# A change to a kernel

A Trainium2 kernel in raw Bass. Each change is traced through the code before it is run; then its result is given, and at the end why.

## The inputs

From the reference program:

~~~python
kernel_name = 'mk_xattn_ffn_d2_seqx_r8_957b13'
~~~

The reference program's inputs, by name, type and shape:

~~~text
x: float32 [4, 256, 256]
ctx_1024: float32 [4, 256, 128]
fside_BxSx2_0: float32 [4, 256, 2]
L0_xattn_Wq: float32 [256, 256]
L0_xattn_Wkv: float32 [128, 512]
L0_xattn_Wout: float32 [256, 256]
L0_xattn_bout: float32 [256]
L0_ffn_router_weight: float32 [16, 256]
L0_ffn_e_bias: float32 [16]
L0_ffn_w_up: float32 [16, 256, 128]
L0_ffn_w_down: float32 [16, 128, 256]
L0_ffn_shared_up: float32 [256, 512]
L0_ffn_shared_down: float32 [512, 256]
L1_xattn_Wq: float32 [256, 256]
L1_xattn_bq: float32 [256]
L1_xattn_Wk: float32 [128, 256]
L1_xattn_bk: float32 [256]
L1_xattn_Wv: float32 [128, 256]
L1_xattn_bv: float32 [256]
L1_xattn_Wkv_dca: float32 [128, 512]
L1_xattn_bkv_dca: float32 [512]
L1_xattn_qn_w: float32 [16]
L1_xattn_qn_b: float32 [16]
L1_xattn_kn_w: float32 [16]
L1_xattn_kn_b: float32 [16]
L1_xattn_kn_dca_w: float32 [16]
L1_xattn_kn_dca_b: float32 [16]
L1_xattn_Wo: float32 [256, 256]
L1_xattn_bo: float32 [256]
L1_ffn_gate_w: float32 [60, 256]
L1_ffn_shared_gate_w: float32 [1, 256]
L1_ffn_w13: float32 [60, 352, 256]
L1_ffn_w2: float32 [60, 256, 176]
L1_ffn_se_gate_up_w: float32 [1408, 256]
L1_ffn_se_down_w: float32 [256, 704]
~~~

## The kernel

This version passes the check below. Parts that the changes do not touch are left out, as marked.

~~~python
from contextlib import ExitStack
import numpy as np
import concourse.bass as bass
from concourse import mybir
from concourse.alu_op_type import AluOpType as ALU
ACT = mybir.ActivationFunctionType
F32 = mybir.dt.float32
BF16 = mybir.dt.bfloat16
U32 = mybir.dt.uint32
AX_X = mybir.AxisListType.X
P = 128
D = 256
KD = D // P
B = 4
S = 256
T = B * S
NT = T // P
QT = S // P
# ... lines 19 to 21 left out
Q_ROWS = (slice(0, 3), slice(3, 6, 2), slice(4, 5))
K_ROWS = (slice(2, 5), slice(0, 6, 5), slice(1, 2))
# ... lines 24 to 27 left out
def bcast(ap, axis, n):
    a = ap.unsqueeze(axis)
    shape = list(a.shape)
    shape[axis] = n
    return a.broadcast_to(shape)
# ... lines 33 to 47 left out
L0 = Layer("l0", 32, 1, float(1.0 / np.sqrt(np.float32(8))))
L1 = Layer("l1", 16, 2, 0.25)
class Chain:
    def __init__(self, eng, sem, base=0):
        self.eng, self.sem, self.base, self.n = eng, sem, base, 0
    def link(self, ins):
        self.n += 1
        ins.then_inc(self.sem, 1)
        self.eng.wait_ge(self.sem, self.base + self.n)
class Mem:
    def __init__(self, nc, ctx):
        self.nc, self.ctx = nc, ctx
        self.stage_sems, self.old_sems = [], []
    def sb(self, name, shape, dt=F32, ctx=None):
        return (ctx or self.ctx).enter_context(self.nc.sbuf_tensor(name, shape, dt))
    def sem(self, name, ctx=None):
        s = (ctx or self.ctx).enter_context(self.nc.semaphore(name))
        if ctx is not None:
            self.stage_sems.append(s)
        return s
# ... lines 68 to 71 left out
def rsqrt_vector(nc, dve, chain, var, eps, work, root_in, root_out, turn=1):
# ... lines 73 to 77 left out
    chain.link(nc.vector.tensor_tensor(t, y, y, ALU.mult))
    chain.link(nc.vector.tensor_tensor(r, t, v, ALU.mult))
    chain.link(nc.vector.tensor_scalar(t, r, -0.5, 1.5, ALU.mult, ALU.add))
    chain.link(nc.vector.tensor_tensor(r, y, t, ALU.mult))
def layernorm_vector(nc, dve, chain, m, eps, root_in, root_out, xn_ready):
# ... lines 83 to 89 left out
    for i in range(NT):
        nc.vector.tensor_scalar(m.xn[:, i, :], m.xs[:, i, :], m.mv[:, i, 0:1], m.rstd[:, 2, i:i + 1],
                                ALU.subtract, ALU.mult).then_inc(xn_ready, 1)
# ... lines 93 to 114 left out
SPLITS = [(src, half, th) for src in ("k", "q") for th in range(2) for half in range(KD)]
# ... lines 116 to 120 left out
def split_tensor(nc, pe, m, s, tiles_ready, parts_taken):
    src, half, th = SPLITS[s]
# ... lines 123 to 126 left out
    for j in range(4):
        ins = nc.tensor.transpose(m.ps[:, SPLIT_BANKS[s % SB], j * P:(j + 1) * P],
                                  tile[:, 4 * th + j, half * P:(half + 1) * P], m.ident[:])
    return ins
def split_writes(sp, m, stacks, s, part_dma):
    src, half, th = SPLITS[s]
    for part, rows in enumerate(Q_ROWS if src == "q" else K_ROWS):
        dst = stacks[src][half * P:(half + 1) * P, rows, th * SW:(th + 1) * SW]
        sp.dma_start(dst, bcast(m.part[:, s % SB, part, :], 1, dst.shape[1])
                     ).then_inc(part_dma[s % SB], 16)
def prep_l0(nc, m, io):
    lay = L0
    with ExitStack() as ctx:
        def sem(n):
            return m.sem("p0_" + n, ctx)
# ... lines 142 to 207 left out
        def _(dve):
            chain = Chain(dve, step)
            dve.wait_ge(ld_pos, 16)
            for f, freq in enumerate((1.0, 10000.0 ** -0.5)):
                for k, phase in enumerate((0.0, np.pi / 2)):
                    ins = nc.vector.tensor_scalar(ang[:, k, :, f::2], pos[:], float(np.float32(freq)),
                                                  float(phase), ALU.mult, ALU.add)
            chain.link(ins)
            chain.link(nc.vector.tensor_scalar(turns[:], ang[:], float(0.5 / np.pi), ROUNDER, ALU.mult, ALU.add))
            chain.link(nc.vector.tensor_scalar(trig[:], turns[:], ROUNDER, float(-2 * np.pi), ALU.subtract, ALU.mult))
# ... lines 218 to 223 left out
            for n in range(2 * NT):
# ... lines 225 to 232 left out
                for k in range(2):
                    w = trig[:, k, i, :]
                    wb = w.unsqueeze(1).unsqueeze(3).broadcast_to([P, 32, 4, 2])
                    ins = nc.vector.tensor_tensor(rot[:, n % 2, k, :].rearrange("p (h a e) -> p h a e", h=32, a=4),
                                                  src, wb, ALU.mult)
# ... lines 238 to 309 left out
PROBS = 4
# ... lines 311 to 314 left out
def load_unit(sp, m, lay, qs, ks, loaded, u, b):
# ... lines 316 to 320 left out
    for dst, src in ((qs, "q"), (ks, "k")):
        for k, row in enumerate(tiles):
            dims = (g * G + k * GT) * hd
            stack = m.stacks[lay.name][src][dims:dims + GT * hd, :, bt * S:(bt + 1) * S]
            sp.dma_start(dst[row:row + lay.rows, b, :, :], stack.rearrange("(h d) j t -> (d j) h t", d=hd)
                         ).then_inc(loaded[b], 16)
def load_ones(pool, m, io, lay, ks):
    for b in range(UNIT_BUFS[lay.name]):
        for k in range(lay.row_tiles):
            row = k * P // 2
            pool.dma_start(ks[row + lay.rows:row + lay.krows, b, :, :],
                           io[lay.name + "_ones"][:, 0:G // lay.row_tiles, :]).then_inc(m.ones_ld[lay.name], 16)
def attention(nc, m, lay, io):
# ... lines 334 to 337 left out
    CT = 4 // SH
# ... lines 339 to 346 left out
    with ExitStack() as ctx:
        def sem(n):
            return m.sem(lay.name + "a_" + n, ctx)
# ... lines 350 to 354 left out
        prob = m.sb(lay.name + "_prob", [P, PROBS, 2, QT, S], ctx=ctx)
# ... lines 356 to 359 left out
        zero_row = m.rest[0:1, 0, 0:2 * S]
# ... lines 361 to 376 left out
        def _(sp):
            def shift_rows(u, b):
                sp.wait_ge(negT_ready, u + 1)
                for k, row in enumerate(tiles):
                    for r in range(2 * SH):
                        sp.dma_start(qs[row + R + r:row + R + r + 1, b, :, :],
# ... lines 383 to 393 left out
        def _(pool):
            nc.gpsimd.memset(zero_row, 0.0).then_inc(zero_row_set, 1)
            if lay is L1:
                load_ones(pool, m, io, lay, ks)
            def normalise(c):
# ... lines 399 to 404 left out
                for q in range(QT):
                    dst = m.attn[:, bt * QT + q, col:col + HG * hd]
                    weight = bcast(rec[:, c % 2, q, :], 2, hd)
# ... lines 408 to 415 left out
                    ins = nc.gpsimd.tensor_tensor(out, src, weight, ALU.mult)
                ins.then_inc(weighted, 1)
                if SH == 2:
                    pool.wait_ge(weighted, c + 1)
                    parts = ctxv[:, c % 2, :, :, :].rearrange("p q (n s) e -> p q n s e", s=SH)
                    dst = m.attn[:, bt * QT:(bt + 1) * QT, col + c % 2 * CT * hd:col + (c % 2 + 1) * CT * hd]
                    nc.gpsimd.tensor_tensor(dst.rearrange("p q (n e) -> p q n e", e=hd),
                                            parts[:, :, :, 0, :], parts[:, :, :, 1, :], ALU.add)
# ... lines 424 to 427 left out
        def _(pe):
            turned = [0]
            maxed = [0]
            def scores(n):
# ... lines 432 to 438 left out
                for qt in range(QT):
                    for k in range(2):
                        _, row, col = lay.place(i, k)
                        ins = nc.tensor.matmul(ps[:, score_bank(n) + k, qt * S:(qt + 1) * S],
                                               qs[row:row + R, u % NBUF, col, qt * P:(qt + 1) * P],
                                               ks[row:row + R, u % NBUF, col, :], start=True, stop=True)
# ... lines 445 to 458 left out
            def shifted_scores(n):
# ... lines 460 to 465 left out
                for kt in range(QT):
                    for k in range(2):
                        _, row, col = lay.place(i, k)
                        ins = nc.tensor.matmul(ps[:, 2 + 2 * (n % 2) + k, kt * S:(kt + 1) * S],
                                               ks[row:row + lay.krows, b, col, kt * P:(kt + 1) * P],
                                               qs[row:row + lay.krows, b, col, :], start=True, stop=True)
                ins.then_inc(t_ps, 1)
            def values(c):
# ... lines 474 to 476 left out
                for kt in range(QT):
                    for j in range(CT):
                        n, k = CT // 2 * c + j % (CT // 2), j // (CT // 2)
                        head = n // UP % GR * G + lay.place(n % UP, k)[0]
                        row = j * P // CT
                        ins = nc.tensor.matmul(ps[row:row + W, 6, (c % 2) * S:(c % 2 + 1) * S],
                                               v[:, n // UP // GR * QT + kt, head, :], prob[:, n % PROBS, k, kt, :],
# ... lines 484 to 498 left out
            nc.tensor.matmul(ps[:, 6, :], m.ones_row[:], zero_row, start=True, stop=True)
# ... lines 500 to 516 left out
        def _(dve):
            m.clear_sems(dve)
            chain = Chain(dve, step)
            def maxima(n):
                u, i = n // UP, n % UP
                first, second = (lay.place(i, k)[0] for k in range(2))
                dve.wait_ge(s_ps, n + 1)
                pair = ps[:, score_bank(n):score_bank(n) + 2, :].rearrange("p k (q t) -> p k q t", q=QT)
                for s, (lo, hi) in enumerate(cuts):
                    ins = nc.vector.reduce_max(
                        mx[:, u % 2, :, s, first:second + 1:second - first].rearrange("p q k -> p k q"),
                        pair[:, :, :, lo:hi], AX_X)
                ins.then_inc(s_max, 1)
            def negated(u):
# ... lines 531 to 533 left out
                chain.link(nc.vector.tensor_scalar(neg[:, u % 2, :, :, 0, :], mx[:, u % 2, :, :, :],
                                                   -1.0, None, ALU.mult))
                for q in range(QT):
                    ins = nc.vector.scalar_tensor_tensor(neg[:, u % 2, q, :, 1, :], mx[:, u % 2, q, :, :], -1.0,
                                                         neg[:, u % 2, q, :, 0, :], ALU.mult, ALU.subtract)
# ... lines 539 to 559 left out
        def _(act):
# ... lines 561 to 566 left out
            def exponentials(n):
# ... lines 568 to 570 left out
                nc.scalar.activation(prob[:, n % PROBS, :, :, :].rearrange("p h k q -> p (h k q)"),
# ... lines 572 to 594 left out
def attention_output(nc, m, name, w_dram, b_dram, v_bias=None):
    with ExitStack() as ctx:
        def sem(n):
            return m.sem(name + n, ctx)
        w = m.sb(name + "w", [P, KD, D], ctx=ctx)
        b = m.sb(name + "b", [P, D], ctx=ctx)
        ld, bias_ld, bias_added = (sem(n) for n in ("ld", "bias_ld", "bias_added"))
# ... lines 602 to 604 left out
        def _(sp):
            sp.dma_start(w[:], w_dram.rearrange("(c p) n -> p c n", p=P)).then_inc(ld, 16)
            sp.dma_start(b[:], b_dram.partition_broadcast(P)).then_inc(bias_ld, 16)
        @block.tensor
        def _(pe):
            for i in range(NT + 1):
# ... lines 611 to 614 left out
                if i == 1:
                    pe.wait_ge(ld, 16)
# ... lines 617 to 630 left out
        def _(dve):
            dve.wait_ge(bias_ld, 16)
            nc.vector.tensor_tensor(m.xs[:], m.xs[:], bcast(b[:], 1, NT), ALU.add).then_inc(bias_added, 1)
# ... lines 634 to 650 left out
GRP, GSZ = 4, 4
def route_l0(nc, m, io):
    with ExitStack() as ctx:
        def sem(n):
            return m.sem("r0_" + n, ctx)
        def sb(n, shape, dt=F32):
            return m.sb("r0_" + n, [P] + shape, dt, ctx)
        rw, bias, iota = sb("rw", [KD, E0]), sb("bias", [E0]), sb("iota", [E0])
# ... lines 659 to 663 left out
        rank, masked = sb("rank", [NT, GRP]), sb("masked", [NT, E0])
        top8, idx8, idxf = sb("top8", [NT, 8]), sb("idx8", [NT, 8], U32), sb("idxf", [NT, 8])
        hot, den = sb("hot", [2, NT, E0]), sb("den", [NT])
        ld, step, root_in, root_out, xn_ready, xt_ps, xt_ready, logit_ps, score_ready = (sem(n) for n in (
            "ld", "step", "root_in", "root_out", "xn_ready", "xt_ps", "xt_ready", "logit_ps", "score_ready"))
        block = ctx.enter_context(nc.Block())
        @block.sync
        def _(sp):
            sp.dma_start(rw[:], io["L0_router_T"].rearrange("(c p) n -> p c n", p=P)).then_inc(ld, 16)
            sp.dma_start(bias[:], io["L0_ffn_e_bias"].partition_broadcast(P)).then_inc(ld, 16)
            sp.dma_start(iota[:], io["iota"][0:E0].partition_broadcast(P)).then_inc(ld, 16)
            sp.dma_start(later[:], io["later"].partition_broadcast(P)).then_inc(ld, 16)
# ... lines 676 to 678 left out
        def _(pe):
            pe.wait_ge(ld, 64)
# ... lines 681 to 691 left out
        def _(dve):
# ... lines 693 to 696 left out
            dve.wait_ge(ld, 64)
            dve.wait_ge(score_ready, 1)
            link(v.tensor_tensor(biased[:], score[:], bcast(bias[:], 1, NT), ALU.add))
# ... lines 700 to 708 left out
            mine, other = bcast(gs, 3, GRP), bcast(gs, 2, GRP)
            v.tensor_tensor(more[:], other, mine, ALU.is_gt)
            link(v.tensor_tensor(same[:], other, mine, ALU.is_equal))
            same_earlier = hot[:, 0, :, :].rearrange("p i (g h) -> p i g h", g=GRP)
            link(v.tensor_tensor(same_earlier, same[:], bcast(later[:], 1, NT), ALU.mult))
            link(v.tensor_tensor(same[:], more[:], same_earlier, ALU.add))
            link(v.tensor_reduce(rank[:], same[:], AX_X, ALU.add))
            link(v.tensor_scalar(gsum[:].rearrange("p (i g) -> p i g", g=GRP), rank[:], 1.5, None, ALU.is_lt))
            link(v.tensor_tensor(hot[:, 0, :, :].rearrange("p i (g h) -> p (i g) h", g=GRP),
                                 biased[:].rearrange("p i (g h) -> p (i g) h", g=GRP),
                                 bcast(gsum[:], 2, GSZ), ALU.mult))
            link(v.tensor_scalar(masked[:], hot[:, 0, :, :], 0.0, None, ALU.add))
            top_indices(nc, link, masked, top8, idx8, idxf)
            for j in range(2):
                ins = v.tensor_tensor(hot[:, j, :, :], bcast(iota[:], 1, NT), bcast(idxf[:, :, j], 2, E0), ALU.is_equal)
            link(ins)
            link(v.tensor_tensor(masked[:], hot[:, 0, :, :], hot[:, 1, :, :], ALU.add))
            link(v.tensor_tensor(biased[:], masked[:], score[:], ALU.mult))
            link(v.tensor_reduce(den[:], biased[:], AX_X, ALU.add))
            link(v.tensor_scalar(m.rstd[:, 0, :], den[:], 1e-20, None, ALU.add))
            link(v.reciprocal(den[:], m.rstd[:, 0, :]))
            v.tensor_tensor(m.comb[:, :, 0:E0], biased[:], bcast(den[:], 2, E0), ALU.mult)
# ... lines 731 to 748 left out
def load_expert_l0(sp, m, io, e, j):
    sp.dma_start(m.f0_up[:, j, :, :], io["L0_up"][bass.ds(e, 1), :, :].rearrange("a (c p) n -> p (a c) n", p=P)
                 ).then_inc(m.f0_loaded[j], 16)
    sp.dma_start(m.f0_down[:, j, :], io["L0_down"][bass.ds(e, 1), :, :].rearrange("a p n -> p (a n)")
                 ).then_inc(m.f0_loaded[j], 16)
def experts_l0(nc, m, io):
    with ExitStack() as ctx:
        def sem(n):
            return m.sem("f0_" + n, ctx)
# ... lines 758 to 761 left out
        up_ps, relu_done, hid_done, down_ps, added = (sem(n) for n in (
            "up_ps", "relu_done", "hid_done", "down_ps", "added"))
# ... lines 764 to 775 left out
        def _(pe):
            def hidden(n, slot, half, loads, first):
                if half == 0:
                    pe.wait_ge(loaded[slot], 32 * loads)
                if not first:
                    pe.wait_ge(relu_done, n - 1)
                for c in range(KD):
                    ins = nc.tensor.matmul(m.ps[:, half, :], up[:, slot, c, :], m.xT[:, c, half * HT:(half + 1) * HT],
                                           start=(c == 0), stop=(c == KD - 1))
                ins.then_inc(up_ps, 1)
            def outputs(n, slot, half, first):
                pe.wait_ge(hid_done, n + 1)
                for t in range(4):
                    if not first:
                        pe.wait_ge(added, 4 * n + t - 3)
                    nc.tensor.matmul(m.ps[:, 2 + t, 0:D], hid[:, half, t * P:(t + 1) * P], down[:, slot, :],
                                     start=True, stop=True).then_inc(down_ps, 1)
            hidden(0, 0, 0, 1, True)
            def body(g, first, last):
                for k in range(4):
                    n = 4 * g + k
                    if not (last and k == 3):
                        hidden(n + 1, ((k + 1) // 2) % 2, (k + 1) % 2, g + 1 + (k == 3), first and k == 0)
                    outputs(n, k // 2, k % 2, first and k == 0)
            rounds(pe, NG, body)
        @block.scalar
        def _(act):
            def body(g, first, last):
                for k in range(4):
                    n = 4 * g + k
                    act.wait_ge(up_ps, n + 1)
                    if not (first and k < 2):
                        act.wait_ge(hid_done, n - 1)
# ... lines 809 to 811 left out
        def _(pool):
            def body(g, first, last):
                for k in range(4):
                    n = 4 * g + k
                    pool.wait_ge(relu_done, n + 1)
                    if not (first and k < 2):
                        pool.wait_ge(down_ps, 4 * (n - 1))
                    nc.gpsimd.tensor_tensor(hid[:, k % 2, :], relu[:, k % 2, :], relu[:, k % 2, :], ALU.mult
                                            ).then_inc(hid_done, 1)
            rounds(pool, NG, body)
        @block.vector
        def _(dve):
            def body(g, first, last):
                for k in range(4):
                    for t in range(4):
                        i = 4 * (k % 2) + t
                        dve.wait_ge(down_ps, 16 * g + 4 * k + t + 1)
                        nc.vector.scalar_tensor_tensor(
                            m.xs[:, i, :], m.ps[:, 2 + t, 0:D], m.comb[:, i, bass.ds(2 * g + k // 2, 1)], m.xs[:, i, :],
                            ALU.mult, ALU.add).then_inc(added, 1)
# ... lines 832 to 834 left out
HH = NT // 2 * L1.heads
# ... lines 836 to 839 left out
def split1_tensor(nc, pe, m, tile, s, scaled):
    _, half, th = SPLITS[s]
    pe.wait_ge(scaled, th + 1)
    for j in range(4):
        ins = nc.tensor.transpose(m.ps[:, SPLIT_BANKS[s % SB], j * P:(j + 1) * P],
                                  tile[:, 4 * th + j, half * P:(half + 1) * P], m.ident[:])
    return ins
def split1_high(nc, m, s):
    for lo, hi, which in key_groups(s in K_SPLITS):
# ... lines 849 to 853 left out
def split1_rest(nc, m, s):
    for lo, hi, which in key_groups(s in K_SPLITS):
        ins = nc.vector.scalar_tensor_tensor(by_batch(m.rest[:, s % SB, :])[:, :, lo:hi],
                                             by_batch(m.ps[:, SPLIT_BANKS[s % SB], :])[:, :, lo:hi],
                                             m.norm_T[:, NORM_W[which]:NORM_W[which] + 1],
                                             by_batch(m.part[:, s % SB, 0, :])[:, :, lo:hi], ALU.mult, ALU.subtract)
    return ins
def split1_mid(nc, m, s):
    for lo, hi, which in key_groups(s in K_SPLITS):
# ... lines 863 to 867 left out
    for lo, hi, which in key_groups(s in K_SPLITS):
# ... lines 869 to 873 left out
def centre_heads(nc, link, rows, sums):
    n = rows.shape[1] * L1.heads
    split = rows.rearrange("p a (h e) -> p (a h) e", h=L1.heads)
    link(nc.vector.tensor_reduce(sums[:, 0:n], split, AX_X, ALU.add))
    link(nc.vector.tensor_scalar(sums[:, 0:n], sums[:, 0:n], 1.0 / L1.hd, None, ALU.mult))
    return nc.vector.tensor_tensor(split, split, bcast(sums[:, 0:n], 2, L1.hd), ALU.subtract)
# ... lines 880 to 890 left out
def prep_kv1(nc, m, io):
    lay, H, hd = L1, L1.heads, L1.hd
    kc = m.attn
    with ExitStack() as ctx:
        def sem(n):
            return m.sem("pk_" + n, ctx)
        def sb(n, shape):
            return m.sb("pk_" + n, [P] + shape, F32, ctx)
# ... lines 899 to 942 left out
        def _(dve):
# ... lines 944 to 949 left out
            def sum_squares(n):
                dve.wait_ge(squared, n + 1)
                v.tensor_reduce(hvar[:, n, :], sq[:, n % 2, :].rearrange("p (h e) -> p h e", h=H), AX_X, ALU.add
# ... lines 953 to 960 left out
            link(v.tensor_scalar(hwork[:, 0, :], hvar[:].rearrange("p i h -> p (i h)"), 1.0 / hd, 1e-6, ALU.mult, ALU.add))
            rsqrt_vector(nc, dve, chain, hwork[:, 0, :], None, [hwork[:, j, :] for j in range(4)], root_in, root_out)
            for th in range(2):
                tiles = kc[:, 4 * th:4 * th + 4, :].rearrange("p i (h e) -> p (i h) e", h=H)
                v.tensor_tensor(tiles, tiles, bcast(hwork[:, 2, th * HH:(th + 1) * HH], 2, hd), ALU.mult
# ... lines 966 to 1022 left out
def prep_q1(nc, m, io):
    lay, H, hd = L1, L1.heads, L1.hd
    with ExitStack() as ctx:
        def sem(n):
            return m.sem("pq_" + n, ctx)
        def sb(n, shape):
            return m.sb("pq_" + n, [P] + shape, F32, ctx)
# ... lines 1030 to 1062 left out
        def _(dve):
# ... lines 1064 to 1066 left out
            def sum_squares(n):
                dve.wait_ge(squared, n + 1)
                v.tensor_reduce(hvar[:, n, :], sq[:, n % 2, :].rearrange("p (h e) -> p h e", h=H), AX_X, ALU.add
                                ).then_inc(summed, 1)
            def scale_half(th):
                own = slice(th * HH, (th + 1) * HH)
                dve.wait_ge(summed, 4 * th + 4)
                link(v.tensor_scalar(hwork[:, 0, own], hvar[:, 4 * th:4 * th + 4, :].rearrange("p i h -> p (i h)"),
                                     1.0 / hd, 1e-6, ALU.mult, ALU.add))
                rsqrt_vector(nc, dve, chain, hwork[:, 0, own], None, [hwork[:, j, own] for j in range(4)],
                             hroot_in, hroot_out, th + 1)
                tiles = m.q_tm[:, 4 * th:4 * th + 4, :].rearrange("p i (h e) -> p (i h) e", h=H)
                v.tensor_tensor(tiles, tiles, bcast(hwork[:, 2, own], 2, hd), ALU.mult).then_inc(scaled, 1)
# ... lines 1080 to 1101 left out
        def _(act):
# ... lines 1103 to 1108 left out
            def roots(th):
                own = slice(th * HH, (th + 1) * HH)
                act.wait_ge(hroot_in, th + 1)
                nc.scalar.activation(hwork[:, 1, own], hwork[:, 3, own], ACT.Sqrt).then_inc(hroot_out, 1)
# ... lines 1113 to 1135 left out
            mid(2)
            mid(3)
E1, I1, TOP1 = 60, 176, 4
SH1 = 704 // I1
HC = I1 // 2
ROUND = 12
OVER = -(-(T * TOP1 // P) // ROUND) * ROUND
BLOCKS = E1 + OVER
FURTHER = OVER // ROUND
EARLY = 12
RING = 24
# ... lines 1147 to 1152 stand in the diff
def ring_loads(b):
    q, counts = b // 2, 0
    for p in range(q % (RING // 2), q + 1, RING // 2):
        counts += 32 if 2 * p < E1 else 64
    return counts
def load_weights(eng, m, io, b):
    w13, w2, s = ring_slot(m, b)
    sem = m.ew_loaded[b % RING // 2]
    eng.dma_start(w13[:, s:s + 2, :, :], io["L1_w13"][b:b + 2, :, :].rearrange("a (c p) n -> p a c n", p=P)
                  ).then_inc(sem, 16)
    eng.dma_start(w2[:, s:s + 2, :, :], io["L1_w2"][b:b + 2, :, :].rearrange("a (c p) n -> p a c n", p=HC)
                  ).then_inc(sem, 16)
def load_further(sp, m, io, b):
    for a in (b, b + 1):
        w13, w2, s = ring_slot(m, a)
        o = a - E1
        e = sp.value_load(m.over[0:1, 1 + o:2 + o], min_val=0, max_val=E1 - 1)
# ... lines 1170 to 1183 stand in the diff
            return m.sem("r1_" + n, ctx)
        def sb(n, shape, dt=F32, parts=P):
            return m.sb("r1_" + n, [parts] + shape, dt, ctx)
        NC = E1 + 1
        gw, iota = sb("gw", [KD, NC]), m.iota
        logit, prob = sb("logit", [NT, NC]), sb("prob", [NT, E1])
        top, total = sb("top", [NT]), sb("total", [NT])
        topw, idx8, idxf = sb("topw", [NT, 8]), sb("idx8", [NT, 8], U32), sb("idxf", [NT, 8])
        hot = sb("hot", [TOP1, NT, E1])
# ... lines 1193 to 1215 stand in the diff
        ps = m.ps
        block = ctx.enter_context(nc.Block())
        @block.sync
        def _(sp):
            sp.dma_start(gw[:], io["L1_gates_T"].rearrange("(c p) n -> p c n", p=P)).then_inc(ld, 16)
            sp.dma_start(m.iota[:], io["iota"].partition_broadcast(P)).then_inc(ld, 16)
            sp.dma_start(upper[:], io["upper"]).then_inc(ld, 16)
            sp.dma_start(dest[:], io["dest"]).then_inc(ld, 16)
            sp.dma_start(empty[:], io["empty"].partition_broadcast(P)).then_inc(ld, 16)
            for e in range(SH1):
                sp.dma_start(sw13[:, e, :, :], io["L1_shared_w13"][e].rearrange("(c p) n -> p c n", p=P)
                             ).then_inc(sw_loaded[e], 16)
# ... lines 1228 to 1234 stand in the diff
                             ).then_inc(m.x_sent, 16)
            for q in range(PAIRS, RING // 2):
                load_weights(sp, m, io, 2 * q)
        @block.tensor
        def _(pe):
            def gate_up(k):
                i, e = k // SH1, k % SH1
                if i == 0:
                    pe.wait_ge(sw_loaded[e], 32)
                if k >= 2:
                    pe.wait_ge(silu_done, k - 1)
# ... lines 1246 to 1248 left out
                ins.then_inc(gu_ps, 1)
            def turn_hid(k):
                pe.wait_ge(hid_done, k + 1)
                if k >= 2:
                    pe.wait_ge(ht_done, k - 1)
# ... lines 1254 to 1256 left out
                ins.then_inc(ht_ps, 1)
            def outputs(k):
                i, e = k // SH1, k % SH1
                pe.wait_ge(ht_done, k + 1)
                if e == 0 and i >= 2:
                    pe.wait_ge(y_copied, i - 1)
# ... lines 1263 to 1265 left out
                ins.then_inc(y_ps, 1)
            def ranks():
                pe.wait_ge(mask_ready, 1)
                for i in range(NT):
                    for j in range(i + 1):
                        nc.tensor.matmul(ps[:, 7, i * E1:(i + 1) * E1], (upper_bf if j == i else ones_bf)[:],
                                         mask_bf[:, j, :], start=(j == 0), stop=(j == i))
                for j in range(NT):
                    ins = nc.tensor.matmul(ps[:, 6, 0:E1], ones_bf[:], mask_bf[:, j, :],
                                           start=(j == 0), stop=(j == NT - 1))
                ins.then_inc(rank_ps, 1)
            def table(i):
                pe.wait_ge(blk_ready, i + 1)
                for j in range(TOP1):
# ... lines 1280 to 1292 stand in the diff
            gate_up(0)
            gate_up(1)
            turn_hid(0)
            for k in range(STEPS):
                if k + 2 < STEPS:
                    gate_up(k + 2)
                if k + 1 < STEPS:
                    turn_hid(k + 1)
                outputs(k)
                if k == MASK_STEP:
                    ranks()
                if TABLE_STEP <= k < TABLE_STEP + NT:
                    table(k - TABLE_STEP)
        @block.scalar
        def _(act):
            def silu(k):
                act.wait_ge(gu_ps, k + 1)
                if k >= 2:
                    act.wait_ge(hid_done, k - 1)
                nc.scalar.activation(act_g[:, k % 2, :], ps[:, k % 2, 0:I1], ACT.Silu)
                nc.scalar.copy(lin[:, k % 2, :], ps[:, k % 2, I1:2 * I1]).then_inc(silu_done, 1)
            def shared_tile(i):
# ... lines 1315 to 1320 stand in the diff
                                     ).then_inc(y_copied, 1)
            layernorm_scalar(nc, act, m, root_in, root_out)
            for i in range(NT):
                act.wait_ge(xt_ps, i + 1)
                transposed_copy(nc, m, i, 4 + i % 2, m.xT).then_inc(xt_ready, 1)
            act.wait_ge(logit_ready, 1)
            nc.scalar.activation(m.gate[:], logit[:, :, E1], ACT.Sigmoid).then_inc(gate_ready, 1)
            act.wait_ge(exp_in, 1)
            nc.scalar.activation(hot[:, 1, :, :], hot[:, 0, :, :], ACT.Exp).then_inc(exp_out, 1)
            silu(0)
            silu(1)
            for k in range(STEPS):
                act.wait_ge(ht_ps, k + 1)
                if k >= 2:
                    act.wait_ge(y_ps, k - 1)
                nc.scalar.copy(hidT[:, k % 2, :], ps[0:HC, 2 + k % 2, 0:2 * P]).then_inc(ht_done, 1)
                if k + 2 < STEPS:
                    silu(k + 2)
                if k % SH1 == 0 and k >= SH1:
                    shared_tile(k // SH1 - 1)
            shared_tile(NT - 1)
        @block.gpsimd
        def _(pool):
            def multiply(k):
                pool.wait_ge(silu_done, k + 1)
                if k >= 2:
                    pool.wait_ge(ht_ps, k - 1)
                nc.gpsimd.tensor_tensor(hid[:, k % 2, :], act_g[:, k % 2, :], lin[:, k % 2, :], ALU.mult
                                        ).then_inc(hid_done, 1)
# ... lines 1350 to 1356 stand in the diff
                if k + 2 < STEPS:
# ... lines 1358 to 1363 stand in the diff
            chain = Chain(dve, step)
            link, v = chain.link, nc.vector
            layernorm_vector(nc, dve, chain, m, 1e-5, root_in, root_out, xn_ready)
            dve.wait_ge(ld, 80)
            v.tensor_copy(upper_bf[:], upper[:])
            v.memset(ones_bf[:], 1.0)
            v.memset(ones_e[:], 1.0)
            v.tensor_scalar(marks[:], iota[:, 1:1 + NT], float(P), None, ALU.mult)
            dve.wait_ge(logit_ps, 1)
            v.tensor_copy(logit[:].rearrange("p i e -> p (i e)"), ps[:, 6, 0:NT * NC]).then_inc(logit_ready, 1)
            dve.wait_ge(logit_ready, 1)
            lg = logit[:, :, 0:E1]
            link(v.tensor_reduce(top[:], lg, AX_X, ALU.max))
            v.tensor_tensor(hot[:, 0, :, :], lg, bcast(top[:], 2, E1), ALU.subtract).then_inc(exp_in, 1)
            dve.wait_ge(exp_out, 1)
            link(v.tensor_reduce(total[:], hot[:, 1, :, :], AX_X, ALU.add))
            link(v.reciprocal(top[:], total[:]))
            link(v.tensor_tensor(prob[:], hot[:, 1, :, :], bcast(top[:], 2, E1), ALU.mult))
            top_indices(nc, link, prob, topw, idx8, idxf)
            for j in range(TOP1):
# ... lines 1384 to 1392 stand in the diff
            link(v.tensor_tensor(many, bcast(count[:], 2, NT - 1), bcast(marks[:, 0:NT - 1], 1, E1), ALU.is_gt))
            link(v.tensor_reduce(extra[:], many, AX_X, ALU.add))
            link(v.tensor_tensor_scan(incl[:], ones_e[:], extra[:], 0.0, ALU.mult, ALU.add))
            link(v.tensor_tensor(count[:], incl[:], extra[:], ALU.subtract))
            link(v.tensor_tensor(extra[:], count[:], iota[:, 0:E1], ALU.subtract))
# ... lines 1398 to 1407 stand in the diff
            link(v.tensor_scalar(blk[:], turn[:], ROUNDER, None, ALU.subtract))
            v.tensor_tensor(value[:], dest[:], blk[:], ALU.subtract)
            v.scalar_tensor_tensor(low[:], blk[:], float(-P), picked[:], ALU.mult, ALU.add).then_inc(slot_ready, 1)
            dve.wait_ge(slot_ready, 1)
            for i in range(NT):
                if i >= 2:
                    dve.wait_ge(table_ps, i - 1)
                v.tensor_tensor(at_low[:, i % 2, :, :], bcast(iota[:], 1, TOP1), bcast(low[:, :, i], 2, P), ALU.is_equal)
                for j in range(TOP1):
                    for a, val in enumerate((value[:, j, i:i + 1], topw[:, i, j:j + 1])):
# ... lines 1418 to 1440 stand in the diff
        block = ctx.enter_context(nc.Block())
        ps = m.ps
        def all_rounds(eng, run):
            blocks = eng.value_load(m.over[0:1, 0:1], min_val=0, max_val=OVER)
            run(0, E1)
            for r in range(FURTHER):
                with eng.If(blocks > r * ROUND):
                    run(E1 + r * ROUND, E1 + (r + 1) * ROUND)
        @block.sync
        def _(sp):
            def loads(first, last):
                for b in range(max(first, RING), last, 2):
                    sp.wait_ge(y_ps, b - RING + 2)
                    if b < E1:
                        load_weights(sp, m, io, b)
                    else:
                        load_further(sp, m, io, b)
            all_rounds(sp, loads)
        @block.gpsimd
        def _(pool):
# ... lines 1461 to 1475 stand in the diff
                        fetch(b + FETCH)
# ... lines 1477 to 1483 stand in the diff
            def turn_x(b):
                pe.wait_ge(x_loaded[b % XBUF], 16 * (b // XBUF + 1))
                if b >= 2:
                    pe.wait_ge(xt_done, b - 1)
                for c in range(KD):
                    ins = nc.tensor.transpose(ps[:, 6 + b % 2, c * P:(c + 1) * P], xg[:, b % XBUF, c * P:(c + 1) * P],
                                              m.ident[:])
                ins.then_inc(xt_ps, 1)
            def gate_up(b):
                w13, _, s = ring_slot(m, b)
                if b % 2 == 0:
                    pe.wait_ge(m.ew_loaded[b % RING // 2], ring_loads(b))
                pe.wait_ge(xt_done, b + 1)
                if b >= 2:
                    pe.wait_ge(hid_done, b - 1)
# ... lines 1499 to 1501 left out
                ins.then_inc(gu_ps, 1)
            def turn_hid(b):
                pe.wait_ge(hid_done, b + 1)
                if b >= 2:
                    pe.wait_ge(ht_done, b - 1)
# ... lines 1507 to 1509 left out
                ins.then_inc(ht_ps, 1)
            def outputs(b):
                _, w2, s = ring_slot(m, b)
                pe.wait_ge(ht_done, b + 1)
# ... lines 1514 to 1518 left out
                ins.then_inc(y_ps, 1)
            def run(first, last):
                for b in range(first, first + 3):
                    turn_x(b)
                gate_up(first)
                gate_up(first + 1)
                turn_hid(first)
                for b in range(first, last):
# ... lines 1527 to 1535 left out
        def _(act):
            def copy_x(b):
                act.wait_ge(xt_ps, b + 1)
                if b >= 4:
                    act.wait_ge(gu_ps, b - 3)
                nc.scalar.copy(xgT[:, b % 4, :], ps[:, 6 + b % 2, 0:D]).then_inc(xt_done, 1)
            def silu(b):
                act.wait_ge(gu_ps, b + 1)
                if b >= 2:
                    act.wait_ge(hid_done, b - 1)
                nc.scalar.activation(act_g[:, b % 2, :], ps[:, b % 2, 0:I1], ACT.Silu).then_inc(silu_done, 1)
            def run(first, last):
                for b in range(first, first + 3):
                    copy_x(b)
                silu(first)
                silu(first + 1)
                for b in range(first, last):
                    act.wait_ge(ht_ps, b + 1)
                    if b >= 2:
                        act.wait_ge(y_ps, b - 1)
                    nc.scalar.copy(hidT[:, b % 2, :], ps[0:HC, 2 + b % 2, 0:2 * P]).then_inc(ht_done, 1)
# ... lines 1557 to 1562 left out
        def _(dve):
            def multiply(b):
                dve.wait_ge(silu_done, b + 1)
                if b >= 2:
                    dve.wait_ge(ht_ps, b - 1)
                nc.vector.tensor_tensor(hid[:, b % 2, :], act_g[:, b % 2, :], ps[:, b % 2, I1:2 * I1], ALU.mult
                                        ).then_inc(hid_done, 1)
            m.clear_sems(dve)
            def run(first, last):
                multiply(first)
                multiply(first + 1)
                for b in range(first, last):
                    if b + 2 < last:
                        multiply(b + 2)
                    dve.wait_ge(y_ps, b + 1)
                    if b >= YBUF:
                        dve.wait_ge(y_sent[b % YBUF], 16 * (b // YBUF))
                    nc.vector.tensor_scalar(yb[:, b % YBUF, :], ps[:, 4 + b % 2, 0:D], m.row_w[:, b:b + 1], None,
                                            ALU.mult).then_inc(y_done, 1)
            all_rounds(dve, run)
def combine_and_store(nc, m, out):
    with ExitStack() as ctx:
        def sem(n):
            return m.sem("cs_" + n, ctx)
        yt = m.sb("cs_yt", [P, NT, TOP1, D], ctx=ctx)
# ... lines 1588 to 1590 left out
        tiles = m.y_rows[0:ROWS, :].rearrange("(j i p) d -> i p j d", i=NT, p=P)
# ... lines 1592 to 1614 left out
def build(nc, io, out):
    with ExitStack() as ctx:
# ... lines 1617 to 1631 left out
        m.x_sent, m.stored = m.sem("x_sent"), m.sem("stored")
# ... lines 1633 to 1635 left out
        m.row, m.row_w = m.sb("row", [P, BLOCKS], U32), m.sb("row_w", [P, BLOCKS])
        m.over = m.sb("over", [1, 1 + OVER], U32)
        m.x_rows = nc.dram_tensor("x_rows", [ROWS + BLOCKS, D], F32, kind="Internal").ap()
        m.y_rows = nc.dram_tensor("y_rows", [ROWS + BLOCKS, D], F32, kind="Internal").ap()
# ... lines 1640 to 1642 left out
        with ExitStack() as scope:
            m.ctxT = m.sb("ctxT_sb", [CD, T], ctx=scope)
            m.k_tm = m.sb("k_tm", [P, NT, D], ctx=scope)
            m.q_tm = m.sb("q_tm", [P, NT, D], ctx=scope)
            m.attn = m.sb("attn", [P, NT, D], ctx=scope)
            m.rest = m.sb("rest", [P, SB, SW], ctx=scope)
            m.part = m.sb("part", [P, SB, 3, SW], BF16, ctx=scope)
            m.v1 = m.sb("v1", [P, NT, L1.heads, L1.vw], ctx=scope)
            m.norm_T, m.vb_T = m.sb("norm_T", [P, 6], ctx=scope), m.sb("vb_T", [P, KD], ctx=scope)
# ... lines 1652 to 1667 left out
                m.old_sems, m.stage_sems = m.stage_sems, []
                with ExitStack() as layer:
                    m.f0_up = m.sb("f0_up", [P, 2, KD, I0], ctx=layer)
                    m.f0_down = m.sb("f0_down", [P, 2, D], ctx=layer)
                    m.f0_loaded = [m.sem(f"f0_loaded{j}", layer) for j in range(2)]
                    route_l0(nc, m, io)
                    experts_l0(nc, m, io)
                prep_q1(nc, m, io)
            attention(nc, m, L1, io)
            attention_output(nc, m, "o1_", io["L1_xattn_Wo"], io["L1_xattn_bo"], m.vb_T)
        with ExitStack() as scope:
# ... lines 1679 to 1684 stand in the diff
        combine_and_store(nc, m, out)
def host_layout(inputs):
    io = {n: np.ascontiguousarray(a) for n, a in inputs.items()}
    io["ctxT"] = np.ascontiguousarray(np.asarray(io.pop("ctx_1024")).reshape(T, CD).T)
    io["ident"] = np.eye(P, dtype=np.float32)
    io["ones_row"] = np.ones((1, P), np.float32)
    io["l0_ones"] = np.ones((2, G, S), np.float32)
    keys = np.arange(S) < MAIN
    io["l1_ones"] = np.broadcast_to(np.stack([keys, keys, ~keys, ~keys])[:, None, :], (4, G, S)).astype(np.float32)
    io["pmask"] = np.ascontiguousarray(np.stack([keys, ~keys]).astype(np.float32).reshape(2, QT, P).transpose(2, 1, 0))
    io["iota"] = np.arange(P, dtype=np.float32)
# ... lines 1696 to 1716 left out
    dest = np.arange(ROWS, dtype=np.float32).reshape(TOP1, NT, P) - ROWS
    io["dest"] = np.ascontiguousarray(dest.transpose(2, 0, 1))
    io["empty"] = np.arange(ROWS, ROWS + BLOCKS, dtype=np.float32)
# ... lines 1720 to 1732 left out
~~~

## The check

Each version is built for the chip and then run in the instruction-level simulator with its race detector on. The run must end, and the outputs must be finite and agree with the reference within bounds. A version can fail by a data race, a semaphore race, a deadlock, NaN or inf, wrong values, a read of memory that it has not written, or a refusal by the build. The simulator fills memory that was never written with NaN and refuses most reads of bytes that still belong to an earlier tile.

## Change 1, to the kernel above

~~~diff
--- before.py
+++ after.py
@@ -1147,6 +1147,7 @@
 PAIRS = EARLY // 2
 ROWS = TOP1 * T
 MASK_STEP, TABLE_STEP = 7, 15
+XBUF, YBUF, FETCH = 11, 4, 8
 def ring_slot(m, b):
     s = b % RING
     return (m.ew13, m.ew2, s) if s < EARLY else (m.ew13b, m.ew2b, s - EARLY)
@@ -1170,14 +1171,19 @@
         for w, dram, pp in ((w13, "L1_w13", P), (w2, "L1_w2", HC)):
             sp.dma_start(w[:, s, :, :], io[dram][bass.ds(e, 1), :, :].rearrange("a (c p) n -> p (a c) n", p=pp)
                          ).then_inc(m.ew_loaded[b % RING // 2], 16)
-def further_blocks(nc, link, m, over_cmp, over_f, incl):
-    v, iota = nc.vector, m.iota
-    link(v.tensor_tensor(over_cmp[:], bcast(incl[:], 1, OVER), bcast(iota[:, 0:OVER], 2, E1), ALU.is_le))
-    link(v.tensor_reduce(over_f[:, 1:1 + OVER], over_cmp[:], AX_X, ALU.add))
+def further_blocks(nc, link, m, cmp, over_f, incl):
+    v, iota, half = nc.vector, m.iota, OVER // 2
+    for a in range(2):
+        own = slice(a * half, (a + 1) * half)
+        link(v.tensor_tensor(cmp, bcast(incl[:], 1, half), bcast(iota[:, own], 2, E1), ALU.is_le))
+        link(v.tensor_reduce(over_f[:, 1 + a * half:1 + (a + 1) * half], cmp, AX_X, ALU.add))
     v.tensor_copy(over_f[:, 0:1], incl[:, E1 - 1:E1])
-    link(v.tensor_scalar(over_cmp[:, 0, 0:OVER], over_f[:, 1:1 + OVER], float(E1 - 1), None, ALU.min))
+    link(v.tensor_scalar(cmp[:, 0, 0:OVER], over_f[:, 1:1 + OVER], float(E1 - 1), None, ALU.min))
     v.tensor_copy(m.over[:, 0:1], over_f[0:1, 0:1])
-    v.tensor_copy(m.over[:, 1:1 + OVER], over_cmp[0:1, 0, 0:OVER])
+    v.tensor_copy(m.over[:, 1:1 + OVER], cmp[0:1, 0, 0:OVER])
+def fetch_rows(nc, m, b):
+    nc.gpsimd.indirect_dma_start(m.xg[:, b % XBUF, :], None, m.x_rows, bass.IndirectOffsetOnAxis(m.row[:, b:b + 1], 0)
+                                 ).then_inc(m.x_loaded[b % XBUF], 16)
 def route_shared_l1(nc, m, io):
     with ExitStack() as ctx:
         def sem(n):
@@ -1193,23 +1199,25 @@
         mask_bf = sb("mask_bf", [NT, E1], BF16)
         upper, upper_bf, ones_bf = sb("upper", [P]), sb("upper_bf", [P], BF16), sb("ones_bf", [P], BF16)
         count, marks, extra, incl = sb("count", [E1]), sb("marks", [NT]), sb("extra", [E1]), sb("incl", [E1])
-        shift, slot_of, picked = sb("shift", [E1]), sb("slot_of", [NT, E1]), sb("picked", [TOP1, NT])
+        shift, picked = sb("shift", [E1]), sb("picked", [TOP1, NT])
+        slot_of = logit[:, :, 0:E1]
         ones_e = sb("ones_e", [E1])
         dest, turn, blk, low, value = (sb(n, [TOP1, NT]) for n in ("dest", "turn", "blk", "low", "value"))
         at_low, at_blk = sb("at_low", [2, TOP1, P]), sb("at_blk", [2, TOP1, 2 * BLOCKS])
         many = at_blk[:, 0, :, :].rearrange("p j n -> p (j n)")[:, 0:E1 * (NT - 1)].rearrange("p (e n) -> p e n", e=E1)
+        over_cmp = at_blk[:].rearrange("p a j n -> p (a j n)")[:, 0:OVER // 2 * E1].rearrange("p (o e) -> p o e", e=E1)
         row_f, empty = sb("row_f", [BLOCKS]), sb("empty", [BLOCKS])
-        over_cmp, over_f = sb("over_cmp", [OVER, E1]), sb("over_f", [1 + OVER])
+        over_f = sb("over_f", [1 + OVER])
         act_g, lin, hid, hidT = sb("act_g", [2, I1]), sb("lin", [2, I1]), sb("hid", [2, I1]), sb("hidT", [2, 2 * P], parts=HC)
         ysh = sb("ysh", [2, D])
-        zero_row = sb("zero_row", [D], parts=BLOCKS)
+        zero_row = ysh[0:BLOCKS, 0, :]
         ld, step, root_in, root_out, xn_ready, xt_ps, xt_ready, logit_ps, logit_ready, exp_in, exp_out = (
             sem(n) for n in ("ld", "step", "root_in", "root_out", "xn_ready", "xt_ps", "xt_ready", "logit_ps",
                              "logit_ready", "exp_in", "exp_out"))
-        mask_ready, rank_ps, gate_ready, slot_ready, blk_ready, table_ps = (sem(n) for n in (
-            "mask_ready", "rank_ps", "gate_ready", "slot_ready", "blk_ready", "table_ps"))
-        gu_ps, silu_done, hid_done, ht_ps, ht_done, y_ps, y_copied, added, zero_set = (sem(n) for n in (
-            "gu_ps", "silu_done", "hid_done", "ht_ps", "ht_done", "y_ps", "y_copied", "added", "zero_set"))
+        mask_ready, rank_ps, gate_ready, slot_ready, blk_ready, table_ps, row_ready = (sem(n) for n in (
+            "mask_ready", "rank_ps", "gate_ready", "slot_ready", "blk_ready", "table_ps", "row_ready"))
+        gu_ps, silu_done, hid_done, ht_ps, ht_done, y_ps, y_copied, added, zero_set, zero_sent = (sem(n) for n in (
+            "gu_ps", "silu_done", "hid_done", "ht_ps", "ht_done", "y_ps", "y_copied", "added", "zero_set", "zero_sent"))
         sw_loaded = [sem(f"sw_loaded{e}") for e in range(SH1)]
         sw13, sw2 = sb("sw13", [SH1, KD, 2 * I1]), sb("sw2", [SH1, 2, D], parts=HC)
         STEPS = SH1 * NT
@@ -1228,7 +1236,7 @@
                 sp.dma_start(sw2[:, e, :, :], io["L1_shared_w2"][e].rearrange("(c p) n -> p c n", p=HC)
                              ).then_inc(sw_loaded[e], 16)
             sp.wait_ge(zero_set, 1)
-            sp.dma_start(m.x_rows[ROWS:ROWS + BLOCKS, :], zero_row[:]).then_inc(m.x_sent, 16)
+            sp.dma_start(m.x_rows[ROWS:ROWS + BLOCKS, :], zero_row).then_inc(zero_sent, 16)
             sp.wait_ge(xn_ready, NT)
             for j in range(TOP1):
                 sp.dma_start(m.x_rows[j * T:(j + 1) * T, :].rearrange("(i p) d -> p i d", p=P), m.xn[:]
@@ -1280,13 +1288,13 @@
                     ins = nc.tensor.matmul(ps[:, 6, 0:2 * BLOCKS], at_low[:, i % 2, j, :], at_blk[:, i % 2, j, :],
                                            start=(i == 0 and j == 0), stop=(i == NT - 1 and j == TOP1 - 1))
                 ins.then_inc(table_ps, 1)
-            pe.wait_ge(ld, 80)
             for i in range(NT):
                 pe.wait_ge(xn_ready, i + 1)
                 if i >= 2:
                     pe.wait_ge(xt_ready, i - 1)
                 transpose_tile(nc, m, 4 + i % 2, m.xn[:, i, :]).then_inc(xt_ps, 1)
             pe.wait_ge(xt_ready, NT)
+            pe.wait_ge(ld, 80)
             for i in range(NT):
                 ins = matmul_tile(nc, ps[:, 6, i * NC:(i + 1) * NC], m.xT, i, gw)
             ins.then_inc(logit_ps, 1)
@@ -1315,6 +1323,7 @@
                 act.wait_ge(y_ps, SH1 * (i + 1))
                 if i == 0:
                     act.wait_ge(gate_ready, 1)
+                    act.wait_ge(zero_sent, 16)
                 if i >= 2:
                     act.wait_ge(added, i - 1)
                 nc.scalar.activation(ysh[:, i % 2, :], ps[:, 4 + i % 2, 0:D], ACT.Identity, scale=m.gate[:, i:i + 1]
@@ -1350,7 +1359,7 @@
             def add_tile(i):
                 pool.wait_ge(y_copied, i + 1)
                 nc.gpsimd.tensor_tensor(m.xs[:, i, :], m.xs[:, i, :], ysh[:, i % 2, :], ALU.add).then_inc(added, 1)
-            nc.gpsimd.memset(zero_row[:], 0.0).then_inc(zero_set, 1)
+            nc.gpsimd.memset(zero_row, 0.0).then_inc(zero_set, 1)
             multiply(0)
             multiply(1)
             for k in range(STEPS):
@@ -1358,6 +1367,12 @@
                     multiply(k + 2)
                 if k % SH1 == 2 and k >= SH1:
                     add_tile(k // SH1 - 1)
+                if STEPS - FETCH <= k + 2 < STEPS:
+                    b = k + 2 - STEPS + FETCH
+                    if b == 0:
+                        pool.wait_ge(row_ready, 1)
+                        pool.wait_ge(m.x_sent, 16 * TOP1)
+                    fetch_rows(nc, m, b)
             add_tile(NT - 1)
         @block.vector
         def _(dve):
@@ -1384,9 +1399,9 @@
                 ins = v.tensor_tensor(hot[:, j, :, :], bcast(iota[:, 0:E1], 1, NT), bcast(idxf[:, :, j], 2, E1),
                                       ALU.is_equal)
             link(ins)
-            v.tensor_tensor(slot_of[:], hot[:, 0, :, :], hot[:, 1, :, :], ALU.add)
+            v.tensor_tensor(slot_of, hot[:, 0, :, :], hot[:, 1, :, :], ALU.add)
             link(v.tensor_tensor(prob[:], hot[:, 2, :, :], hot[:, 3, :, :], ALU.add))
-            v.tensor_tensor(mask_bf[:], slot_of[:], prob[:], ALU.add).then_inc(mask_ready, 1)
+            v.tensor_tensor(mask_bf[:], slot_of, prob[:], ALU.add).then_inc(mask_ready, 1)
             dve.wait_ge(mask_ready, 1)
             dve.wait_ge(rank_ps, 1)
             link(v.tensor_copy(count[:], ps[:, 6, 0:E1]))
@@ -1398,10 +1413,10 @@
             link(v.tensor_scalar(shift[:], extra[:], float(E1 - 1), float(P), ALU.add, ALU.mult))
             rank = ps[:, 7, 0:NT * E1].rearrange("p (i e) -> p i e", i=NT)
             link(v.tensor_scalar(prob[:], rank, float(P), None, ALU.is_ge))
-            link(v.tensor_tensor(slot_of[:], prob[:], bcast(shift[:], 1, NT), ALU.mult))
-            link(v.tensor_tensor(prob[:], slot_of[:], rank, ALU.add))
-            link(v.scalar_tensor_tensor(slot_of[:], bcast(iota[:, 0:E1], 1, NT), float(P), prob[:], ALU.mult, ALU.add))
-            link(v.tensor_tensor(hot[:], hot[:], bcast(slot_of[:], 1, TOP1), ALU.mult))
+            link(v.tensor_tensor(slot_of, prob[:], bcast(shift[:], 1, NT), ALU.mult))
+            link(v.tensor_tensor(prob[:], slot_of, rank, ALU.add))
+            link(v.scalar_tensor_tensor(slot_of, bcast(iota[:, 0:E1], 1, NT), float(P), prob[:], ALU.mult, ALU.add))
+            link(v.tensor_tensor(hot[:], hot[:], bcast(slot_of, 1, TOP1), ALU.mult))
             link(v.tensor_reduce(picked[:], hot[:], AX_X, ALU.add))
             link(v.tensor_scalar(value[:], picked[:], 1.0 / P, float(0.5 / P - 0.5), ALU.mult, ALU.add))
             link(v.tensor_scalar(turn[:], value[:], ROUNDER, None, ALU.add))
@@ -1418,23 +1433,21 @@
                         ins = v.tensor_scalar(at_blk[:, i % 2, j, a * BLOCKS:(a + 1) * BLOCKS], iota[:, 0:BLOCKS],
                                               blk[:, j, i:i + 1], val, ALU.is_equal, ALU.mult)
                 ins.then_inc(blk_ready, 1)
-            further_blocks(nc, link, m, over_cmp, over_f, incl)
             dve.wait_ge(table_ps, NT)
             link(v.tensor_tensor(row_f[:], ps[:, 6, 0:BLOCKS], empty[:], ALU.add))
-            v.tensor_copy(m.row[:], row_f[:])
+            v.tensor_copy(m.row[:], row_f[:]).then_inc(row_ready, 1)
             v.tensor_copy(m.row_w[:], ps[:, 6, BLOCKS:2 * BLOCKS])
-XBUF, YBUF, FETCH = 12, 4, 9
+            further_blocks(nc, link, m, over_cmp, over_f, incl)
 def routed_l1(nc, m, io):
     with ExitStack() as ctx:
         def sem(n):
             return m.sem("f2_" + n, ctx)
-        xg = m.sb("f2_xg", [P, XBUF, D], ctx=ctx)
+        xg, x_loaded = m.xg, m.x_loaded
         xgT = m.sb("f2_xgT", [P, 4, D], ctx=ctx)
         act_g = m.sb("f2_act_g", [P, 2, I1], ctx=ctx)
         hid = m.sb("f2_hid", [P, 2, I1], ctx=ctx)
         hidT = m.sb("f2_hidT", [HC, 2, 2 * P], ctx=ctx)
         yb = m.sb("f2_yb", [P, YBUF, D], ctx=ctx)
-        x_loaded = [sem(f"x_loaded{j}") for j in range(XBUF)]
         y_sent = [sem(f"y_sent{j}") for j in range(YBUF)]
         xt_ps, xt_done, gu_ps, silu_done, hid_done, ht_ps, ht_done, y_ps, y_done = (sem(n) for n in (
             "xt_ps", "xt_done", "gu_ps", "silu_done", "hid_done", "ht_ps", "ht_done", "y_ps", "y_done"))
@@ -1461,15 +1474,13 @@
             def fetch(b):
                 if b >= XBUF:
                     pool.wait_ge(xt_ps, b - XBUF + 1)
-                nc.gpsimd.indirect_dma_start(xg[:, b % XBUF, :], None, m.x_rows,
-                                             bass.IndirectOffsetOnAxis(m.row[:, b:b + 1], 0)
-                                             ).then_inc(x_loaded[b % XBUF], 16)
+                fetch_rows(nc, m, b)
             def send(b):
                 pool.wait_ge(y_done, b + 1)
                 nc.gpsimd.indirect_dma_start(m.y_rows, bass.IndirectOffsetOnAxis(m.row[:, b:b + 1], 0),
                                              yb[:, b % YBUF, :], None).then_inc(y_sent[b % YBUF], 16)
             def run(first, last):
-                for b in range(first, first + FETCH):
+                for b in range(first, first + FETCH if first else 0):
                     fetch(b)
                 for b in range(first, last):
                     if b + FETCH < last:
@@ -1477,7 +1488,6 @@
                     send(b)
                 for b in range(last - YBUF, last):
                     pool.wait_ge(y_sent[b % YBUF], 16 * (b // YBUF + 1))
-            pool.wait_ge(m.x_sent, 16 * (TOP1 + 1))
             all_rounds(pool, run)
         @block.tensor
         def _(pe):
@@ -1679,6 +1689,8 @@
             m.ew13b = m.sb("ew13b", [P, RING - EARLY, KD, 2 * I1], ctx=scope)
             m.ew2b = m.sb("ew2b", [HC, RING - EARLY, 2, D], ctx=scope)
             m.iota = m.sb("iota", [P, P], ctx=scope)
+            m.xg = m.sb("xg", [P, XBUF, D], ctx=scope)
+            m.x_loaded = [m.sem(f"x_loaded{j}", scope) for j in range(XBUF)]
             m.old_sems, m.stage_sems = m.stage_sems, []
             route_shared_l1(nc, m, io)
             routed_l1(nc, m, io)
~~~

### Trace

1. Hunks in order.
- Constants move up: XBUF 12→11, FETCH 9→8, YBUF 4.
- `further_blocks` works in two halves on a passed `cmp`. `fetch_rows` is new and uses `m.xg`, `m.row`, `m.x_rows`, `m.x_loaded`.
- `route_shared_l1`: `slot_of` becomes a view of `logit`, `over_cmp` of `at_blk`, `zero_row` of `ysh`. New semaphores are `row_ready` and `zero_sent`.
- The zero DMA now increments `zero_sent`. The PE wait on `ld` moves below the transposes. ACT waits on `zero_sent` at tile 0.
- Pool issues fetches 0..7 near its end. DVE signals `row_ready`, and `further_blocks` moves last.
- `routed_l1` takes `m.xg` and `m.x_loaded`, skips its first prologue and drops the `x_sent` wait.
- The build allocates `m.xg` and `m.x_loaded` in `scope`, just above the line that swaps `old_sems`.

2. Sizes. T*TOP1/P = 32, so OVER = 36, BLOCKS = 96, half = 18. The `at_blk` view needs 18*60 = 1080 floats of 2*4*192 = 1536. `cmp[:, 0, 0:OVER]` takes 36 of 60 columns. Both halves are [P,18,60], and the outputs are `over_f` columns 1..18 and 19..36. Each step that rewrites `cmp` follows a linked reduce. Do table matmuls still read `at_blk`? `dve.wait_ge(table_ps, NT)` stands in front, so all eight tables are finished.

3. Space. In the routing stage `m.xg` adds 11*256*4 = 11264 bytes per partition. Removed are `slot_of` 1920, `zero_row` 1024 and `over_cmp` 8640, together 11584. The total falls by 320. In the routed stage 12288 becomes 11264.

4. `slot_of` over `logit[:, :, 0:E1]`. The row is 61 wide. ACT reads only column 60 for `m.gate`, and the view covers 0..59, so the bytes are disjoint. The last reader of `lg` is the subtract that raises `exp_in`, and DVE later passes `exp_out`, so that reader has completed. The new broadcast in `hot[:] * bcast(slot_of, 1, TOP1)` has free dims 4, 8, 60 with steps 0, 61, 1. Three free dims fit the three-dimensional patterns of tensor_tensor, and the passing rot multiply also uses three. Values are written before each read, with links kept.

5. `zero_row = ysh[0:BLOCKS, 0, :]` covers 96 partitions of 256 floats. Pool memsets it, SP waits `zero_set` 1, and the DMA raises `zero_sent` to 16. ACT waits for 16 before its first write of slot 0 (i = 0), and slot 0 is next written at i = 2. Pool's memset is its first instruction, so no cycle arises.

6. PE `ld` wait. The transposes use `m.xn` and `m.ident`, neither loaded under `ld` here. `gw` is first read after `pe.wait_ge(ld, 80)`. Five DMAs make 80. This is ordered.

7. Early fetches. STEPS = 32, so k = 22..29 gives b = 0..7. At k = 22 Pool has issued multiply(24) and add_tile(4), then waits `row_ready`. That needs `table_ps` 8, hence PE table(7) at k = 22. PE first does gate_up(24), turn_hid(23), which needs `hid_done` 24 (Pool has given 25), and outputs(22), which needs only ACT. `blk_ready` 8 needs `table_ps` 6. There is no cycle.
Are the zero rows of `x_rows` written before a fetch reads them? Pool waits only `x_sent` 64 there. However, add_tile(0) waited `y_copied` 1, and ACT raised that after `zero_sent` 16. The order holds transitively. `m.row` is complete at `row_ready`.

8. Routed loop. run(0, 60) has an empty prologue. At b = 0 it fetches 8 into slot 8. At b = 3 it fetches 11 into slot 0 after `xt_ps` 1. At b = 51 it fetches 59. Block 60 starts the further prologue, slot 5, waiting `xt_ps` 50. PE expects 16*(b//11+1), which agrees provided fetches 0..7 keep their 16 in `x_loaded[0..7]`.

9. Does that count survive? `Mem.sem` says `if ctx is not None: self.stage_sems.append(s)`. The new line is `m.x_loaded = [m.sem(f"x_loaded{j}", scope) ...]`, so all eleven are appended to `stage_sems`. The very next line is `m.old_sems, m.stage_sems = m.stage_sems, []`, so they land in `old_sems`, the list of earlier stages' semaphores. By contrast `m.f0_loaded` is created after its swap, and `m.x_sent` has no ctx, so it is never listed.

10. Who consumes `old_sems`? `routed_l1` has `m.clear_sems(dve)` at the start of its vector block; `route_shared_l1` has none, since its vector block opens straight with `chain = Chain(dve, step)`. The body of `clear_sems` is left out. By its name and the two lists, it clears `old_sems`. Previously those were all finished semaphores; now the live `x_loaded` are among them.

11. Following that. The DMAs of fetches 0..7 increment `x_loaded[0..7]` from the previous block. In the routed block PE opens with turn_x(0), `pe.wait_ge(x_loaded[0], 16)`, while DVE clears the same semaphore. No wait orders DVE after the PE wait, and no wait orders Pool's fetch 8 after the clear. If the clear comes first after 16 has landed, PE waits for 16 with the next increment of slot 0 behind `xt_ps` 1, which only PE gives: a hang. If PE passes first, the later count 32 for block 11 would see only 16. Every schedule leaves an unordered clear, which is met before the hang.

12. `row_w` and `m.over` are written after `row_ready`, but their readers are in the next block. They add no fault.

13. Weighing. Memory aliases, zero rows, space and the early-fetch order close. The fault expected is the clear of live `x_loaded` semaphores, unordered with PE's wait, so a semaphore race is forecast, with a hang as the second form. The reserve is the unseen body of `clear_sems`.

Verdict before the run: it fails with a semaphore race (chance of passing: 21 in 100).

### Result

The version failed with a semaphore race.

~~~text
SemaphoreRace: DVE (I-11201) clears semaphore 146:x_loaded0 from 16 to 0 and is not ordered after PE (I-8671)'s wait for it >= 16, which this update can make false again: on hardware the wait may pass before that, after it, or never.
~~~

## Trying a fix

Steps 9 to 11 found it. `x_loaded0` (semaphore 146) enters `stage_sems` just before the swap, so DVE's clear (I-11201) in `routed_l1` takes it from 16 to 0, unordered after PE's wait (I-8671) for 16. The repair tried here keeps all eleven off the list that `routed_l1` clears.

~~~diff
--- before.py
+++ after.py
@@ -1691,6 +1691,6 @@
             m.iota = m.sb("iota", [P, P], ctx=scope)
             m.xg = m.sb("xg", [P, XBUF, D], ctx=scope)
+            m.old_sems, m.stage_sems = m.stage_sems, []
             m.x_loaded = [m.sem(f"x_loaded{j}", scope) for j in range(XBUF)]
-            m.old_sems, m.stage_sems = m.stage_sems, []
             route_shared_l1(nc, m, io)
             routed_l1(nc, m, io)
~~~

After the swap the eleven semaphores join the current `stage_sems`, as `routed_l1`'s own did before the change, so its clear no longer names them. The counts from fetches 0 to 7 survive for PE's waits of 16 and 32. Allocation order and space are unchanged. The reserve is for the left-out body of `clear_sems`, the reuse of semaphore numbers, and any fault the first message hid in the early fetches or the aliases; the printed waits order those. Chance of passing: 86 in 100.

The patched version passed the check.

The run confirms that the patched order of the two lines passes the check; the patched version was not run on a chip. The patch cures the fault: the eleven semaphores are listed after the swap, as `m.f0_loaded` is, so the clear in `routed_l1` no longer takes them. It adds no wait and gives up no part of the change. The body of `clear_sems` stays unseen, and no hunk was tested alone.

## Why change 1 failed

The deciding rule is in the message: an update that can make a wait false again must be ordered after that wait. In the kernel before the change, `x_loaded` was created inside `routed_l1`, after the swap, and fetching began there.

A chip would be harmed (not run): whether the clear or PE's wait comes first, PE can be left waiting for a count that does not come.

The trace in hindsight. Steps 9 to 11 decided it: the listing in `stage_sems`, the swap on the next line, and the clear beside `turn_x(0)`. Those steps hold for the clear, unordered after PE's wait. Recounted: 1920 + 1024 + 8640 = 11584 against 11264, 320 less; fetches 0..7 at k = 22..29; block 11 in slot 0 waits for 32; block 60 in slot 5 waits for `xt_ps` 50.

Step 10 rested on the unseen body of `clear_sems`, judged by its name; the message confirms that it clears `x_loaded0`. The patched version passes with the aliases, the space and the early fetches unchanged, which settles those doubts for the check, not for the chip. The hang named as a second form goes with the clear and is not in the patched version.

To carry over. When a semaphore is moved so that one stage increments it and the next waits on it, check which clear list its creation puts it on, and whether the list is swapped before or after that line.
